# A change to a kernel

A Trainium2 kernel in raw Bass. Each change is traced through the code before it is run; then its result is given, and at the end why.

## The inputs

From the reference program:

~~~python
kernel_name = 'mk_cond_seq_d4_seqx_r8_fd9f0c'
~~~

The reference program's inputs, by name, type and shape:

~~~text
x: float32 [32, 32, 128]
condB_theta: float32 [32]
condB_phi: float32 [32]
itok_B_34_63: int32 [32]
fside_Bx16xSxS_0: float32 [32, 16, 32, 32]
itok_B_0_15: int32 [32]
condB_gatescore: float32 [32]
mask_Bx1xSxS_bk0: bool [32, 1, 32, 32]
L1_cond_W_ada: float32 [128, 256]
L1_cond_b_ada: float32 [256]
L1_cond_Wq: float32 [128, 128]
L1_cond_bq: float32 [128]
L1_cond_Wk: float32 [128, 128]
L1_cond_bk: float32 [128]
L1_cond_Wv: float32 [128, 128]
L1_cond_bv: float32 [128]
L1_cond_Wo: float32 [128, 128]
L1_cond_bo: float32 [128]
L1_cond_W1: float32 [128, 512]
L1_cond_b1: float32 [512]
L1_cond_W2: float32 [512, 128]
L1_cond_b2: float32 [128]
L1_cond_g2: float32 [128]
L1_cond_beta2: float32 [128]
L2_cond_down_W: float32 [32, 128]
L2_cond_down_b: float32 [32]
L2_cond_up_W: float32 [128, 32]
L2_cond_up_b: float32 [128]
L2_cond_expert_W: float32 [16, 32, 32]
L2_cond_expert_b: float32 [16, 32]
L2_cond_domain_emb: float32 [16, 32]
L2_cond_ln_gamma: float32 [128]
L2_cond_ln_beta: float32 [128]
L3_cond_Wq: float32 [128, 128]
L3_cond_bq: float32 [128]
L3_cond_Wk: float32 [128, 128]
L3_cond_bk: float32 [128]
L3_cond_Wv: float32 [128, 128]
L3_cond_bv: float32 [128]
L3_cond_Wo: float32 [128, 128]
L3_cond_bo: float32 [128]
L3_cond_W1: float32 [128, 512]
L3_cond_b1: float32 [512]
L3_cond_W2: float32 [512, 128]
L3_cond_b2: float32 [128]
L3_cond_gamma1: float32 [128]
L3_cond_beta1: float32 [128]
L3_cond_gamma2: float32 [128]
L3_cond_beta2: float32 [128]
~~~

## The kernel

This version passes the check below. Parts that the changes do not touch are left out, as marked.

~~~python
from contextlib import ExitStack
import numpy as np
import concourse.bass as bass
from concourse import mybir
F32 = mybir.dt.float32
BF16 = mybir.dt.bfloat16
I32 = mybir.dt.int32
U8 = mybir.dt.uint8
ALU = mybir.AluOpType
ACT = mybir.ActivationFunctionType
AX = mybir.AxisListType
B, S, D, F, H = 32, 32, 128, 512, 16
DH = D // H
P = 128
CHUNKS = 4
HB = B // CHUNKS
TOK = HB * S
TILES = TOK // P
# ... lines 19 to 26 stand in the diff
MAGIC = 12582912.0
TWO_PI_HI = 6.28125
# ... lines 29 to 35 stand in the diff
        row_sums10 context10 attn_out10 transposes_mid10 ffn_in_010 ffn_in_110 ffn_in_210 ffn_in_310
        ffn_out_a10 ffn_out_b10 ffn_out_c10 adapter_transposes20 bv_out30 adapter_down20 adapter_expert20
        adapter_up20 transposes_in30 project_k30 project_q30 scores30 project_v30 row_sums30 context30
        attn_out30 transposes_mid30 ffn_in_030 ffn_in_130 ffn_in_230 ffn_in_330 ffn_out_a30 ffn_out_b30
# ... lines 40 to 52 left out
        project_v33 row_sums33 context33 attn_out33 transposes_mid33 ffn_in_033 ffn_in_133 ffn_in_233
        ffn_in_333 ffn_out_a33 ffn_out_b33 ffn_out_c33""",
    "DVE": """
        rotate_sines10 rotate10 ada_scale00 ada_rows00 small_operands00 one_hot_domains00 out_bias10
        stats_in10 modulate10 spread_k10 add_bias10 peaks10 subtract_a10 transpose_probs10 normalise10
        middle10 norm_mid10 after_ffn10 out_bias30 adapter_bias20 adapter_out20 adapter_norm20
        stats_adapted30 norm_in30 spread_k30 peaks30 subtract_a30 subtract_b30 transpose_probs30 normalise30
        middle30 norm_mid30 after_ffn30 stats_in11 modulate11 spread_k11 add_bias11 peaks11 subtract_a11
        transpose_probs11 normalise11 middle11 norm_mid11 after_ffn11 adapter_bias21 adapter_out21
        adapter_norm21 stats_adapted31 norm_in31 spread_k31 peaks31 subtract_a31 subtract_b31
        transpose_probs31 normalise31 middle31 norm_mid31 after_ffn31 stats_in12 modulate12 spread_k12
        add_bias12 peaks12 subtract_a12 transpose_probs12 normalise12 middle12 norm_mid12 after_ffn12
        adapter_bias22 adapter_out22 adapter_norm22 stats_adapted32 norm_in32 spread_k32 peaks32
        subtract_a32 subtract_b32 transpose_probs32 normalise32 middle32 norm_mid32 after_ffn32 stats_in13
        modulate13 spread_k13 add_bias13 peaks13 subtract_a13 transpose_probs13 normalise13 middle13
        norm_mid13 after_ffn13 adapter_bias23 adapter_out23 adapter_norm23 stats_adapted33 norm_in33
# ... lines 69 to 84 stand in the diff
        rotate_sines11 rotate11 clear_v11 scale_mask11 rstd_in11 residual_in11 subtract_b11 rstd_mid11
        residual_mid11 adapter_residual21 adapter_rstd21 rstd_in31 residual_in31 rstd_mid31 residual_mid31
        gate_residual31 rotate_sines12 rotate12 clear_v12 scale_mask12 rstd_in12 residual_in12 subtract_b12
        rstd_mid12 residual_mid12 adapter_residual22 adapter_rstd22 rstd_in32 residual_in32 rstd_mid32
# ... lines 89 to 93 left out
for _name, _width in [("bq1", 1), ("bk1", 1), ("bv1", 1), ("g1", 1), ("beta1", 1), ("b11", FC),
                      ("bq3", 1), ("bk3", 1), ("bv3", 1), ("gin3", 1), ("bin3", 1), ("g3", 1),
                      ("beta3", 1), ("b13", FC), ("down_b", 1), ("down_wT", A)]:
    _at = sum(w for _, w in COLS.values())
    COLS[_name] = (_at, _width)
NCOLS = sum(w for _, w in COLS.values())
ROWS = ["ada_scale", "ada_shift", "bo1", "b21", "up_b", "ln_g", "ln_b", "bo3", "b23"]
CONSTS = {}
for _name, _width in [("ident", P), ("kspread", J), ("ones_diag", 32), ("causal", S),
                      ("freq", 1), ("turns", 1), ("phase", 1), ("to_tokens", P), ("expert_no", 1),
                      ("row_e", 1)]:
    _at = sum(w for _, w in CONSTS.values())
    CONSTS[_name] = (_at, _width)
NCONSTS = sum(w for _, w in CONSTS.values())
# ... lines 108 to 128 left out
def cond_seq(nc, x, fside, mask, cols, rows, consts, w_ada, w1, w3, experts, up_wT, scalars, steps,
             domains, out):
    with ExitStack() as ctx:
        def sb(name, shape, dt=F32):
            return ctx.enter_context(nc.sbuf_tensor(name, shape, dt))
        def sem(name):
            return ctx.enter_context(nc.semaphore(name))
        cols_sb = sb("cols_sb", [P, NCOLS])
        rows_sb = sb("rows_sb", [P, len(ROWS), D])
        const_sb = sb("const_sb", [P, NCONSTS])
        wada_sb = sb("wada_sb", [P, 2 * D])
        w_sb = {1: sb("w1_sb", [P, 5 * D + 2 * F]), 3: sb("w3_sb", [P, 5 * D + 2 * F])}
# ... lines 141 to 146 left out
        def col(name):
            at, width = COLS[name]
            return cols_sb[:, at:at + width]
        def row(name):
            return rows_sb[:, ROWS.index(name), :]
        def const(name, rows_=P):
            at, width = CONSTS[name]
            return const_sb[0:rows_, at:at + width]
        ident = const("ident")
        wq, wk, wv, wo, wf1, wf2, wo_turned = ({} for _ in range(7))
        for layer in (1, 3):
            w = w_sb[layer]
# ... lines 159 to 162 left out
        angle = sb("angle", [TB, B // TB, 8])
        turn = sb("turn", [TB, B // TB, 8])
        rot4 = sb("rot4", [TB, B // TB, 9])
        rot = sb("rot", [P, B // TB, 9])
        emb_e = sb("emb_e", [P, B])
        emb_t = sb("emb_t", [P, B])
        emb = sb("emb", [P, P])
        ada_seq = sb("ada_seq", [P, 2 * D])
        of_token = sb("of_token", [P, B, S])
        hot = sb("hot", [E + 1, 6, B])
        wselT = sb("wselT", [A, B, A])
# ... lines 174 to 180 stand in the diff
        def each(name, shape, dt=F32):
            return [sb(f"{name}_{c}", shape, dt) for c in range(CHUNKS)]
        xin = each("xin", [P, TILES, D])
        xrot = each("xrot", [P, TILES, D])
# ... lines 185 to 192 left out
        mv = each("mv", [P, TILES, 2])
        rstd = each("rstd", [P, TILES])
        feat = each("feat", [P, TOK])
        qT = each("qT", [P, TOK])
        ks = each("ks", [P, J, HB, S])
        vs = each("vs", [P, HB, J, 32])
        bias = sb("bias", [P, B, J, S])
        sc = each("sc", [P, HB, J, S])
        peak = each("peak", [P, HB, J])
        pt = each("pt", [P, HB, J, S])
        rsum = each("rsum", [P, TOK])
        ctxT = each("ctxT", [P, TOK])
        act = [k[:, :, :, :].rearrange("p j b s -> p (j b s)").rearrange("p (c n) -> p c n", c=FC) for k in ks]
        hid = [t[0:A, :] for t in ctxT]
        hid2 = [t[0:A, :] for t in rsum]
        ps = [ctx.enter_context(nc.psum_tensor(f"ps_{c}", [P, 4 * TOK], F32)) for c in range(CHUNKS)]
        def slot(c, i, width=TOK):
            return ps[c][:, i * TOK:i * TOK + width]
        def slot_tiles(c, i):
            return slot(c, i).rearrange("p (t n) -> p t n", t=TILES)
        (consts_in, cols_in, ada_rows_in, rows_in, wada_in, small_in, steps_in, up_in, expert_in,
         mask_in, out_done) = (
# ... lines 215 to 226 stand in the diff
            return [sem(f"{name}_{c}") for c in range(CHUNKS)]
        (mask_scaled, ada_made, modulated, transposed, feat_ready, stats_done, scale_made, normed, projected,
         k_spread, q_copied, v_spread, softmax_steps, subtracted, exped, prob_T, ctx_made,
         recip_made, ctx_ready, tokens_made, mid_ready, res_b_ready, mid_b_ready, ffn1_made, ffn_act, post_ready,
         adapter_made, down_act, adapter_steps) = (
            per_chunk(n) for n in ("mask_scaled", "ada_made", "modulated", "transposed", "feat_ready", "stats_done",
                                   "scale_made", "normed", "projected", "k_spread", "q_copied", "v_spread",
# ... lines 234 to 237 left out
        def upto(layer, count, each_layer):
            return (layer // 2) * each_layer + count
        TRANSPOSE = {"in1": 1, "mid1": 2, "adapter": 3, "in3": 4, "mid3": 5}
        PRODUCT = {"attn1": 1, "ffn1": 2, "up": 3, "attn3": 4, "ffn3": 5}
# ... lines 242 to 248 stand in the diff
            return ps[c][:, b0 * P:b1 * P].rearrange("p (n s) -> p n s", s=S)
        def peaks(c, b0=0, b1=HB):
            return peak[c][:, b0:b1, :].rearrange("p b j -> p (b j)").unsqueeze(2)\
                .to_broadcast([P, (b1 - b0) * J, S])
        LAST = CHUNKS - 1
        experts_ps, ebias_ps = ps[LAST][0:A, 0:A * B], ps[LAST][A:2 * A, 0:B]
        seq_ps = slot(2, 0)
        rot_ps, bo1_ps, bo3_ps = slot(1, 2, B // TB * 9), slot(1, 3, D), slot(0, 1, D)
        BANK = HB // 2
# ... lines 258 to 263 left out
        def _(sp):
            sp.dma_start(scalar_sb[:, :, :], scalars).then_inc(small_in, 16)
            sp.dma_start(const_sb[:, :], consts).then_inc(consts_in, 16)
            sp.dma_start(steps_sb[:, :], steps.partition_broadcast(P)).then_inc(steps_in, 16)
            sp.dma_start(xin[0][:, :, :], x[:, 0:TILES, :]).then_inc(x_in[0], 16)
# ... lines 269 to 283 stand in the diff
            for c in range(CHUNKS):
                sp.wait_ge(post_ready[c], 2 + TILES)
                dst = out.rearrange("(u b) s d -> (b s) u d", b=TB)[:, c * TILES:(c + 1) * TILES, :]
                sp.dma_start(dst, post[c][:, :, :]).then_inc(out_done, 16)
            sp.wait_ge(out_done, 16 * CHUNKS)
        @block.gpsimd
# ... lines 290 to 297 stand in the diff
            def scale_mask(layer, c):
                b0, b1 = c * HB, (c + 1) * HB
                pool.wait_ge(mask_in, 16 * G)
                pool.tensor_scalar(mask_b[:, b0:b1, :], mask_u8[:, b0:b1, :], MASKED, None,
                                   ALU.mult).then_inc(mask_scaled[c], 1)
            def add_row(dst, src, what):
                return pool.tensor_tensor(dst, src, what.unsqueeze(1).to_broadcast([P, TILES, D]), ALU.add)
# ... lines 305 to 311 left out
            def residual_mid(layer, c):
                pool.wait_ge(mid_ready[c], MIDDLE[f"mid{layer}"])
                pool.wait_ge(rows_in, 16)
                add_row(mid_b[c][:, :, :], mid[c][:, :, :], row(f"b2{layer}")).then_inc(mid_b_ready[c], 1)
            def gate_residual(layer, c):
                t0 = c * TILES
                gate = rot[:, t0:t0 + TILES, 8:9].to_broadcast([P, TILES, D])
                for n, (what, op) in enumerate([(res[c][:, :, :], ALU.subtract), (gate, ALU.mult),
                                                (res[c][:, :, :], ALU.add)]):
                    pool.wait_ge(mid_b_ready[c], upto(3, n + 1, 1))
# ... lines 322 to 329 left out
            def rotate_sines(layer, c):
                pool.wait_ge(x_in[min(c, 1)], 16 if c == 0 else 16 * (CHUNKS - 1))
                pool.wait_ge(rot_set, 1)
                t0 = c * TILES
                x5 = xin[c][:, :, :].rearrange("p t (i a f) -> p t i a f", a=2, f=2)
                sin_part = norm[c][:, :, :].rearrange("p t (i a f) -> p t i a f", a=2, f=2)
                s4 = rot[:, t0:t0 + TILES, 4:8].rearrange("p t (a f) -> p t a f", f=2)
                for i in range(2):
                    pool.tensor_tensor(sin_part[:, :, :, :, i], x5[:, :, :, :, 1 - i],
                                      s4[:, :, :, i].unsqueeze(2).to_broadcast([P, TILES, D // 4, 2]),
                                      ALU.mult).then_inc(modulated[c], 1)
            def rotate(layer, c):
                t0 = c * TILES
                x4 = xin[c][:, :, :].rearrange("p t (i f) -> p t i f", f=4)
                pool.tensor_tensor(xrot[c][:, :, :].rearrange("p t (i f) -> p t i f", f=4), x4,
                                  rot[:, t0:t0 + TILES, 0:4].unsqueeze(2).to_broadcast([P, TILES, D // 4, 4]),
                                  ALU.mult).then_inc(modulated[c], 1)
                pool.wait_ge(modulated[c], 3)
                pool.tensor_tensor(xrot[c][:, :, :], xrot[c][:, :, :], norm[c][:, :, :],
                                  ALU.add).then_inc(modulated[c], 1)
            run_steps("POOL", {
                "rotate_sines": rotate_sines, "rotate": rotate,
                "rstd_in": lambda layer, c: norm_scale(f"in{layer}", c), "clear_v": clear_v, "scale_mask": scale_mask,
                "residual_in": residual_in, "subtract_b": subtract_b,
                "rstd_mid": lambda layer, c: norm_scale(f"mid{layer}", c), "residual_mid": residual_mid,
                "gate_residual": gate_residual, "adapter_residual": adapter_residual,
# ... lines 356 to 376 stand in the diff
                    sca.preload_act_table_set("natural_log_exp_and_others")
                    tables[0] = "log_exp"
            log_exp_tables()
            def take_experts(layer, c):
                sca.wait_ge(sel_made, 1)
                sca.copy(wselT[:, :, :].rearrange("a b o -> a o b"),
                         experts_ps.rearrange("a (o b) -> a o b", b=B)).then_inc(sel_set, 1)
                sca.copy(ebias[:, :], ebias_ps).then_inc(sel_set, 1)
            def features(which, c, at_slot, affine=None):
                sca.wait_ge(transposed[c], TRANSPOSE[which])
                sca.wait_ge(cols_in, 16)
                if affine:
                    ins = sca.activation(feat[c][:, :], slot(c, at_slot), ACT.Identity, scale=col(affine[0]),
                                         bias=col(affine[1]))
                else:
                    ins = sca.activation(feat[c][:, :], slot(c, at_slot), ACT.Copy)
                ins.then_inc(feat_ready[c], 1)
            def features_in(layer, c):
# ... lines 395 to 400 stand in the diff
                sca.activation(qT[c][:, :], slot(c, 0), ACT.Identity, bias=col(f"bq{layer}")).then_inc(q_copied[c], 1)
            def spread_v(layer, c):
                sca.wait_ge(projected[c], upto(layer, 5, 5))
                sca.wait_ge(mask_scaled[c], 1)
                for g in range(G):
                    src = slot(c, 1)[g * 32:(g + 1) * 32, :].rearrange("p (n d) -> p n d", d=DH)
                    dst = vs[c][g * 32:(g + 1) * 32].rearrange("p b j f -> p (b j) f")
                    sca.copy(dst[:, :, g * DH:(g + 1) * DH], src).then_inc(v_spread[c], 1)
            def exps(layer, c):
                log_exp_tables()
                sca.wait_ge(softmax_steps[c], upto(layer, SOFTMAX_STEPS[layer], SOFTMAX_STEPS[1]))
                if layer == 1:
                    sca.wait_ge(subtracted[c], 1)
                sca.activation(rows_of(sc, c), rows_of(sc, c), ACT.Exp).then_inc(exped[c], 1)
            def recip(layer, c):
                log_exp_tables()
                sca.wait_ge(ctx_made[c], upto(layer, 1, 2))
                sca.activation(rsum[c][:, :], slot(c, 2), ACT.Ln).then_inc(recip_made[c], 1)
                sca.wait_ge(recip_made[c], upto(layer, 1, 2))
                sca.activation(rsum[c][:, :], rsum[c][:, :], ACT.Exp, scale=-1.0).then_inc(recip_made[c], 1)
            def gelu(layer, c, i):
                func = ACT.Gelu_apprx_sigmoid if layer == 1 else ACT.Gelu
                tables[0] = "gelu"
                sca.wait_ge(ffn1_made[c], upto(layer, 2 * (i // 2) + 2, FC))
                sca.activation(act[c][:, i, :], slot(c, i), func,
                               bias=col(f"b1{layer}")[:, i:i + 1]).then_inc(ffn_act[c], 1)
            def adapter_gelu(layer, c):
                sca.wait_ge(adapter_made[c], 1)
                tables[0] = "gelu"
                sca.activation(hid[c], slot(c, 0)[0:A, :], ACT.Gelu,
# ... lines 431 to 437 stand in the diff
                "adapter_features": lambda layer, c: features("adapter", c, 3), "adapter_gelu": adapter_gelu})
        @block.tensor
        def _(pe):
            def transpose_tiles(src, c, at_slot, tile_ready=None):
                for t in range(TILES):
                    if tile_ready:
# ... lines 444 to 454 stand in the diff
                      rot4[:, :, :].rearrange("p t c -> p (t c)"), start=True, stop=True).then_inc(rot_spread, 1)
            def choose_experts(layer, c):
                pe.wait_ge(expert_in, 48)
                pe.wait_ge(hot_set, 1)
                for o in range(A):
                    pe.matmul(experts_ps[:, o * B:(o + 1) * B], expert_sb[:, o * A:(o + 1) * A],
                              hot[:, 5, :], start=True, stop=True)
                pe.matmul(ebias_ps, expert_sb[0:E, A * A:A * A + A], hot[0:E, 5, :], start=True,
# ... lines 463 to 474 stand in the diff
                if layer == 1:
                    pe.wait_ge(rot_set, 1)
                else:
                    pe.wait_ge(post_ready[0], 1)
                pe.matmul(bo1_ps if layer == 1 else bo3_ps, col(f"bv{layer}").to_broadcast([P, P]), wo[layer], start=True,
# ... lines 480 to 486 stand in the diff
                    b0 = c * HB + t * TB
                    last = pe.matmul(ps[c][:, t * 2 * D:(t + 1) * 2 * D],
                                     of_token[:, b0:b0 + TB, :].rearrange("p b s -> p (b s)"),
                                     ada_seq[:, :], start=True, stop=True)
                last.then_inc(ada_made[c], 1)
            def transposes_in(layer, c):
                if layer == 1:
                    if c == 1:
                        pe.wait_ge(bo_set, 1)
                    transpose_tiles(res, c, 3, (modulated[c], 4 + TILES + 1))
# ... lines 497 to 507 stand in the diff
                pe.wait_ge(softmax_steps[c], 1 if layer == 1 else upto(3, 3, SOFTMAX_STEPS[1]))
                for b in range(HB):
                    for g in range(G):
                        at = 32 * group_in(g, b // BANK)
                        last = pe.matmul(slot(c, 1)[g * 32:(g + 1) * 32, b * 32:(b + 1) * 32],
                                         feat[c][:, b * S:(b + 1) * S], wv[layer][:, at:at + 32],
                                         start=True, stop=True)
                last.then_inc(projected[c], 1)
# ... lines 516 to 522 stand in the diff
                    if layer == 1:
                        b0 = c * HB + bank * BANK
                        masks = mask_b[:, b0:b0 + BANK, :].unsqueeze(2).to_broadcast([P, BANK, J, S])
                    else:
                        masks = causal_b[:, :].unsqueeze(1).to_broadcast([P, BANK * J, S])
                    for quadrant in range(G):
                        g = group_in(quadrant, bank)
                        rows_g, rows_out = slice(g * 32, (g + 1) * 32), slice(quadrant * 32, (quadrant + 1) * 32)
                        pe.matmul(ps[c][rows_out, bank * BANK * P:(bank + 1) * BANK * P], ident_b[rows_g, rows_g],
                                  masks[rows_g], start=True, stop=False)
                for i in range(BANK):
                    for bank in range(2):
                        b = bank * BANK + i
                        for quadrant in range(G):
                            g = group_in(quadrant, bank)
                            rows_g, rows_out = slice(g * 32, (g + 1) * 32), slice(quadrant * 32, (quadrant + 1) * 32)
                            last = pe.matmul(ps[c][rows_out, b * P:(b + 1) * P], qT[c][rows_g, b * S:(b + 1) * S],
                                             ks[c][rows_g, :, b, :], start=False, stop=(i == BANK - 1))
                        if i == BANK - 1:
                            last.then_inc(projected[c], 1)
            def row_sums(layer, c):
                pe.wait_ge(prob_T[c], upto(layer, 1, 1))
                for j in range(J):
                    last = pe.matmul(slot(c, 2)[32 * j:32 * j + 32, :], const("ones_diag"), pt[c][:, :, j, :],
                                     start=True, stop=True)
                last.then_inc(ctx_made[c], 1)
            def context(layer, c):
                pe.wait_ge(v_spread[c], upto(layer, J, J))
                for b in range(HB):
                    for j in range(J):
                        last = pe.matmul(slot(c, 0)[32 * j:32 * j + 32, b * S:(b + 1) * S],
                                         vs[c][:, b, j, :], pt[c][:, b, j, :], start=True, stop=True)
                last.then_inc(ctx_made[c], 1)
            def attn_out(layer, c):
                pe.wait_ge(ctx_ready[c], upto(layer, 1, 1))
                for t in range(TILES):
                    last = pe.matmul(slot(c, 3)[:, t * D:(t + 1) * D], ctxT[c][:, t * P:(t + 1) * P],
                                     (wo, wo_turned)[t * TB // BANK][layer], start=True, stop=True)
                last.then_inc(tokens_made[c], 1)
# ... lines 562 to 567 left out
            def ffn_out(layer, c, parts):
                for t, i in parts:
                    pe.wait_ge(ffn_act[c], upto(layer, max(i + 1, 2), FC))
                    last = pe.matmul(slot(c, 0)[:, t * D:(t + 1) * D], act[c][:, i, t * P:(t + 1) * P],
                                     wf2[layer][:, i, :], start=(i == 0), stop=(i == FC - 1))
                if parts[-1] == (TILES - 1, FC - 1):
                    last.then_inc(tokens_made[c], 1)
# ... lines 575 to 577 left out
            def adapter_down(layer, c):
                pe.wait_ge(feat_ready[c], TRANSPOSE["adapter"])
                pe.matmul(slot(c, 0)[0:A, :], col("down_wT"), feat[c][:, :], start=True, stop=True)\
                    .then_inc(adapter_made[c], 1)
            def adapter_expert(layer, c):
                pe.wait_ge(down_act[c], 1)
                for b in range(HB):
                    last = pe.matmul(slot(c, 2)[0:A, b * S:(b + 1) * S], wselT[:, c * HB + b, :],
                                     hid[c][:, b * S:(b + 1) * S], start=True, stop=True)
                last.then_inc(adapter_made[c], 1)
            def adapter_up(layer, c):
                pe.wait_ge(adapter_steps[c], 1)
                pe.wait_ge(up_in, 16)
                for t in range(TILES):
                    last = pe.matmul(slot(c, 0)[:, t * D:(t + 1) * D], hid2[c][:, t * P:(t + 1) * P], up_sb[:, :],
                                     start=True, stop=True)
                last.then_inc(tokens_made[c], 1)
# ... lines 595 to 607 left out
        def _(dve):
# ... lines 609 to 613 left out
            def reduce_angle(a, t, turns, phase):
                link(dve.tensor_scalar(t, a, 1 / (2 * np.pi), turns, ALU.mult, ALU.add))
                link(dve.tensor_scalar(t, t, MAGIC, None, ALU.add))
                link(dve.tensor_scalar(t, t, -MAGIC, None, ALU.add))
                link(dve.scalar_tensor_tensor(a, t, -TWO_PI_HI, a, ALU.mult, ALU.add))
# ... lines 619 to 625 stand in the diff
                src = scalar_sb[:, which, :]
                for i in (0, 1):
                    dve.tensor_scalar(angle[:, :, 2 * which + i], src, float(np.pi / 2), None, ALU.add)
                dve.tensor_copy(angle[:, :, 4 + 2 * which], src)
                last = dve.tensor_scalar(angle[:, :, 5 + 2 * which], src, -1.0, None, ALU.mult)
            link(last)
            reduce_angle(angle[:, :, :], turn[:, :, :], 0.0, 0.0).then_inc(angles_set, 1)
            dve.wait_ge(consts_in, 16)
            dve.wait_ge(steps_in, 16)
            link(dve.tensor_copy(emb_t[:, :], steps_sb[:, :]))
            link(dve.tensor_scalar(emb_e[:, :], emb_t[:, :], 40.0, const("freq"), ALU.mult, ALU.mult))
            reduce_angle(emb_e[:, :], emb_t[:, :], const("turns"), const("phase")).then_inc(emb_angle, 1)
            dve.wait_ge(rot_spread, 1)
            dve.tensor_copy(rot[:, :, :].rearrange("p t c -> p (t c)"), rot_ps).then_inc(rot_set, 1)
            def one_hot_domains(layer, c):
# ... lines 641 to 643 left out
                dve.tensor_tensor(hot[:, 3, :], hot[:, 0, :], hot[:, 2, :], ALU.is_equal)
                link(dve.tensor_scalar(hot[:, 1, :], hot[:, 2, :], const("expert_no", E + 1), None, ALU.is_equal))
                link(dve.scalar_tensor_tensor(hot[:, 4, :], hot[:, 1, :], const("row_e", E + 1), hot[:, 3, :],
                                              ALU.subtract, ALU.mult))
# ... lines 648 to 653 stand in the diff
                n = NORM[which] * STAT_STEPS
                for t in range(TILES):
                    if tile_ready:
                        dve.wait_ge(tile_ready[0], tile_ready[1] + t)
                    dve.bn_stats(stats[c][:, t, :], src[c][:, t, :]).then_inc(stats_done[c], 1)
# ... lines 659 to 668 stand in the diff
            def rotate_sines(layer, c):
                dve.wait_ge(x_in[min(c, 1)], 16 if c == 0 else 16 * (CHUNKS - 1))
                dve.wait_ge(rot_set, 1)
                t0 = c * TILES
                x5 = xin[c][:, :, :].rearrange("p t (i a f) -> p t i a f", a=2, f=2)
                sin_part = norm[c][:, :, :].rearrange("p t (i a f) -> p t i a f", a=2, f=2)
                s4 = rot[:, t0:t0 + TILES, 4:8].rearrange("p t (a f) -> p t a f", f=2)
                for i in range(2):
                    dve.tensor_tensor(sin_part[:, :, :, :, i], x5[:, :, :, :, 1 - i],
                                      s4[:, :, :, i].unsqueeze(2).to_broadcast([P, TILES, D // 4, 2]),
                                      ALU.mult).then_inc(modulated[c], 1)
            def rotate(layer, c):
                t0 = c * TILES
                x4 = xin[c][:, :, :].rearrange("p t (i f) -> p t i f", f=4)
                dve.tensor_tensor(xrot[c][:, :, :].rearrange("p t (i f) -> p t i f", f=4), x4,
                                  rot[:, t0:t0 + TILES, 0:4].unsqueeze(2).to_broadcast([P, TILES, D // 4, 4]),
                                  ALU.mult).then_inc(modulated[c], 1)
                dve.wait_ge(modulated[c], 3)
                dve.tensor_tensor(xrot[c][:, :, :], xrot[c][:, :, :], norm[c][:, :, :],
                                  ALU.add).then_inc(modulated[c], 1)
            def ada_scale(layer, c):
                dve.wait_ge(ada_rows_in, 16)
                link(dve.tensor_scalar(row("ada_scale"), row("ada_scale"), 1.0, None, ALU.add))
            def ada_rows(layer, c):
                dve.wait_ge(seq_made, 1)
                dve.tensor_tensor(ada_seq[:, :], seq_ps, rows_sb[:, 0:2, :].rearrange("p r n -> p (r n)"),
                                  ALU.add).then_inc(emb_set, 1)
            def stats_in1(layer, c):
                dve.wait_ge(modulated[c], 4)
# ... lines 698 to 704 stand in the diff
                                             ada[:, t, 0, :], ALU.subtract, ALU.mult).then_inc(modulated[c], 1)
                for t in range(TILES):
                    dve.wait_ge(modulated[c], 4 + t + 1)
                    dve.scalar_tensor_tensor(res[c][:, t, :], norm[c][:, t, :], rstd[c][:, t:t + 1],
                                             ada[:, t, 1, :], ALU.mult, ALU.add).then_inc(modulated[c], 1)
            def out_bias(layer, c):
                dve.wait_ge(bo_made, layer // 2 + 1)
                dve.wait_ge(rows_in, 16)
                if layer == 3:
                    dve.wait_ge(adapter_made[0], 2)
                dve.tensor_tensor(bo_all[:, layer // 2, :], bo1_ps if layer == 1 else bo3_ps, row(f"bo{layer}"),
                                  ALU.add).then_inc(bo_set, 1)
# ... lines 717 to 725 stand in the diff
                dve.wait_ge(bias_in[c], 16)
                for i, (b0, b1) in enumerate(banks):
                    dve.wait_ge(projected[c], 3 + i)
                    dve.tensor_tensor(rows_of(sc, c, b0, b1), score_rows(c, b0, b1),
                                      bias[:, c * HB + b0:c * HB + b1].rearrange("p b j s -> p (b j) s"),
                                      ALU.add).then_inc(softmax_steps[c], 1)
            def peaks_of(layer, c):
                for i, (b0, b1) in enumerate(banks):
                    if layer == 1:
                        dve.wait_ge(softmax_steps[c], i + 1)
                    else:
                        dve.wait_ge(projected[c], upto(3, 3 + i, 5))
# ... lines 738 to 740 left out
            def subtract_a(layer, c):
                bank = banks[0]
                dve.wait_ge(softmax_steps[c], 3 if layer == 1 else upto(3, 1, SOFTMAX_STEPS[1]))
                dve.tensor_tensor(rows_of(sc, c, *bank), rows_of(sc, c, *bank) if layer == 1 else score_rows(c, *bank),
                                  peaks(c, *bank), ALU.subtract).then_inc(softmax_steps[c], 1)
            def subtract_b(layer, c):
                bank = banks[1]
                dve.wait_ge(softmax_steps[c], upto(3, 2, SOFTMAX_STEPS[1]))
                dve.tensor_tensor(rows_of(sc, c, *bank), score_rows(c, *bank), peaks(c, *bank),
                                  ALU.subtract).then_inc(softmax_steps[c], 1)
            def transpose_probs(layer, c):
                dve.wait_ge(exped[c], upto(layer, 1, 1))
                dve.transpose(pt[c][:, :, :, :].rearrange("p b j s -> p (b j s)"),
                              sc[c][:, :, :, :].rearrange("p b j s -> p (b j s)")).then_inc(prob_T[c], 1)
            def normalise(layer, c):
                dve.wait_ge(ctx_made[c], upto(layer, 2, 2))
                dve.wait_ge(recip_made[c], upto(layer, 2, 2))
                dve.tensor_tensor(ctxT[c][:, :], slot(c, 0), rsum[c][:, :], ALU.mult).then_inc(ctx_ready[c], 1)
            def middle(layer, c):
                dve.wait_ge(tokens_made[c], PRODUCT[f"attn{layer}"])
                dve.wait_ge(res_b_ready[c], upto(layer, 1, 1))
                dve.tensor_tensor(mid[c][:, :, :], slot_tiles(c, 3), res_b[c][:, :, :],
                                  ALU.add).then_inc(mid_ready[c], 1)
# ... lines 764 to 767 left out
            def after_ffn(layer, c):
                dve.wait_ge(tokens_made[c], PRODUCT[f"ffn{layer}"])
                if layer == 1:
                    dve.wait_ge(mid_b_ready[c], 1)
                    dve.tensor_tensor(post[c][:, :, :], slot_tiles(c, 0), mid_b[c][:, :, :],
                                      ALU.add).then_inc(post_ready[c], 1)
                else:
                    dve.wait_ge(mid_b_ready[c], upto(3, 4, 1))
                    for t in range(TILES):
                        dve.scalar_tensor_tensor(post[c][:, t, :], slot_tiles(c, 0)[:, t, :],
                                                 rot[:, c * TILES + t, 8:9], mid_b[c][:, t, :], ALU.mult,
                                                 ALU.add).then_inc(post_ready[c], 1)
            def adapter_bias(layer, c):
                dve.wait_ge(adapter_made[c], 2)
                dve.tensor_tensor(hid2[c].rearrange("a (b s) -> a b s", b=HB),
                                  slot(c, 2)[0:A, :].rearrange("a (b s) -> a b s", b=HB),
                                  ebias[:, c * HB:(c + 1) * HB].unsqueeze(2).to_broadcast([A, HB, S]),
                                  ALU.add).then_inc(adapter_steps[c], 1)
            def adapter_out(layer, c):
                dve.wait_ge(tokens_made[c], PRODUCT["up"])
                dve.wait_ge(post_ready[c], 2)
                dve.tensor_tensor(mid[c][:, :, :], slot_tiles(c, 0), post_b[c][:, :, :],
                                  ALU.add).then_inc(mid_ready[c], 1)
# ... lines 791 to 797 stand in the diff
                for t in range(TILES):
                    dve.wait_ge(adapter_steps[c], 1 + t + 1)
                    dve.scalar_tensor_tensor(res[c][:, t, :], norm[c][:, t, :], rstd[c][:, t:t + 1],
                                             row("ln_b"), ALU.mult, ALU.add).then_inc(adapter_steps[c], 1)
# ... lines 802 to 805 left out
            run_steps("DVE", {
# ... lines 807 to 809 left out
                "spread_k": spread_k, "add_bias": add_bias, "peaks": peaks_of, "subtract_a": subtract_a,
# ... lines 811 to 814 left out
def kernel(**inputs):
# ... lines 816 to 836 left out
    fside = a["fside_Bx16xSxS_0"].reshape(B, G, J, S, S).transpose(3, 0, 1, 2, 4)
# ... lines 838 to 864 left out
~~~

## The check

Each version is built for the chip and then run in the instruction-level simulator with its race detector on. The run must end, and the outputs must be finite and agree with the reference within bounds. A version can fail by a data race, a semaphore race, a deadlock, NaN or inf, wrong values, a read of memory that it has not written, or a refusal by the build. The simulator fills memory that was never written with NaN and refuses most reads of bytes that still belong to an earlier tile.

## Change 1, to the kernel above

~~~diff
--- before.py
+++ after.py
@@ -19,8 +19,8 @@
 TB = P // S
 G = D // 32
 J = 32 // DH
+KD = J // 2
 FC = F // P
-NQKV = 3 * D
 A, E = 32, 16
 EPS = 1e-5
 MASKED = -1e30
@@ -29,7 +29,6 @@
 TWO_PI_LO = 2 * np.pi - TWO_PI_HI
 PI_BELOW = 3.1415925
 NSTAT = 6
-WARM_UP = (10, 4, 2)
 ORDER = {
     "PE": """
         bv_out10 choose_experts00 ada10 transposes_in10 project_k10 project_q10 scores10 project_v10
@@ -69,16 +68,18 @@
         spread_k33 peaks33 subtract_a33 subtract_b33 transpose_probs33 normalise33 middle33 norm_mid33
         after_ffn33""",
     "ACT": """
-        take_experts00 features_in10 copy_q10 exps10 spread_v10 recip10 features_mid10 gelu_010 gelu_110
-        gelu_210 gelu_310 adapter_features20 adapter_gelu20 features_in30 copy_q30 exps30 spread_v30 recip30
-        features_mid30 gelu_030 gelu_130 gelu_230 gelu_330 features_in11 copy_q11 exps11 spread_v11 recip11
-        features_mid11 gelu_011 gelu_111 gelu_211 gelu_311 adapter_features21 adapter_gelu21 features_in31
-        copy_q31 exps31 spread_v31 recip31 features_mid31 gelu_031 gelu_131 gelu_231 gelu_331 features_in12
-        copy_q12 exps12 spread_v12 recip12 features_mid12 gelu_012 gelu_112 gelu_212 gelu_312
-        adapter_features22 adapter_gelu22 features_in32 copy_q32 exps32 spread_v32 recip32 features_mid32
-        gelu_032 gelu_132 gelu_232 gelu_332 features_in13 copy_q13 exps13 spread_v13 recip13 features_mid13
-        gelu_013 gelu_113 gelu_213 gelu_313 adapter_features23 adapter_gelu23 features_in33 copy_q33 exps33
-        spread_v33 recip33 features_mid33 gelu_033 gelu_133 gelu_233 gelu_333""",
+        take_experts00 features_in10 spread_k_rest10 copy_q10 exps10 spread_v10 recip10 features_mid10
+        gelu_010 gelu_110 gelu_210 gelu_310 adapter_features20 adapter_gelu20 features_in30 spread_k_rest30
+        copy_q30 exps30 spread_v30 recip30 features_mid30 gelu_030 gelu_130 gelu_230 gelu_330 features_in11
+        spread_k_rest11 copy_q11 exps11 spread_v11 recip11 features_mid11 gelu_011 gelu_111 gelu_211
+        gelu_311 adapter_features21 adapter_gelu21 features_in31 spread_k_rest31 copy_q31 exps31 spread_v31
+        recip31 features_mid31 gelu_031 gelu_131 gelu_231 gelu_331 features_in12 spread_k_rest12 copy_q12
+        exps12 spread_v12 recip12 features_mid12 gelu_012 gelu_112 gelu_212 gelu_312 adapter_features22
+        adapter_gelu22 features_in32 spread_k_rest32 copy_q32 exps32 spread_v32 recip32 features_mid32
+        gelu_032 gelu_132 gelu_232 gelu_332 features_in13 spread_k_rest13 copy_q13 exps13 spread_v13 recip13
+        features_mid13 gelu_013 gelu_113 gelu_213 gelu_313 adapter_features23 adapter_gelu23 features_in33
+        spread_k_rest33 copy_q33 exps33 spread_v33 recip33 features_mid33 gelu_033 gelu_133 gelu_233
+        gelu_333""",
     "POOL": """
         clear_v10 scale_mask10 rstd_in10 residual_in10 subtract_b10 rstd_mid10 residual_mid10
         adapter_residual20 adapter_rstd20 rstd_in30 residual_in30 rstd_mid30 residual_mid30 gate_residual30
@@ -174,7 +175,7 @@
         ebias = sb("ebias", [A, B])
         bo_all = sb("bo_all", [P, 2, D])
         half_pow = sb("half_pow", [P, TILES])
-        warm = sb("warm", [P, 4 * P], BF16)
+        k_bias = sb("k_bias", [P, 2, J])
         mask_b = sb("mask_b", [P, B, S], BF16)
         ident_b = sb("ident_b", [P, P], BF16)
         causal_b = sb("causal_b", [P, S], BF16)
@@ -215,12 +216,11 @@
             sem(n) for n in ("consts_in", "cols_in", "ada_rows_in", "rows_in", "wada_in", "small_in",
                              "steps_in", "up_in", "expert_in", "mask_in", "out_done"))
         w_in = {1: sem("w1_in"), 3: sem("w3_in")}
-        wqkv_in = sem("wqkv_in")
         x_in = [sem("x_in_0"), sem("x_in_rest")]
         bias_in = [sem(f"bias_in_{c}") for c in range(CHUNKS)]
-        (pool_setup, warm_set, token_map_set, angles_set, sin_set, rot_spread, rot_set, emb_angle, emb_silu, emb_set,
+        (pool_setup, angles_set, sin_set, rot_spread, rot_set, emb_angle, emb_silu, emb_set,
          dve_steps, hot_set, sel_made, sel_set, bo_made, bo_set, small_set, seq_made) = (
-            sem(n) for n in ("pool_setup", "warm_set", "token_map_set", "angles_set", "sin_set", "rot_spread", "rot_set", "emb_angle",
+            sem(n) for n in ("pool_setup", "angles_set", "sin_set", "rot_spread", "rot_set", "emb_angle",
                              "emb_silu", "emb_set", "dve_steps", "hot_set", "sel_made",
                              "sel_set", "bo_made", "bo_set", "small_set", "seq_made"))
         def per_chunk(name):
@@ -242,7 +242,7 @@
         NORM = {"in1": 0, "mid1": 1, "adapter": 2, "in3": 3, "mid3": 4}
         NORMED = {"mid1": 1, "in3": 2, "mid3": 3}
         MIDDLE = {"mid1": 1, "adapter": 2, "mid3": 3}
-        STAT_STEPS = 2 * TILES + 1
+        STAT_STEPS = 2 * TILES
         def rows_of(tensor, c, b0=0, b1=HB):
             return tensor[c][:, b0:b1].rearrange("p b j s -> p (b j) s")
         def score_rows(c, b0=0, b1=HB):
@@ -269,15 +269,13 @@
             sp.dma_start(wada_sb[:, :], w_ada).then_inc(wada_in, 16)
             sp.dma_start(rows_sb[:, 0:2, :], rows[0:2, :].partition_broadcast(P)).then_inc(ada_rows_in, 16)
             sp.dma_start(cols_sb[:, :], cols).then_inc(cols_in, 16)
-            sp.dma_start(w_sb[1][:, 0:NQKV], w1[:, 0:NQKV]).then_inc(wqkv_in, 16)
+            sp.dma_start(w_sb[1][:, :], w1).then_inc(w_in[1], 16)
+            sp.dma_start(rows_sb[:, 2:, :], rows[2:, :].partition_broadcast(P)).then_inc(rows_in, 16)
+            for c in range(1, CHUNKS):
+                sp.dma_start(xin[c][:, :, :], x[:, c * TILES:(c + 1) * TILES, :]).then_inc(x_in[1], 16)
             for g in range(G):
                 sp.dma_start(mask_u8[g * S:(g + 1) * S, :, :], mask).then_inc(mask_in, 16)
-            for c in range(1, CHUNKS):
-                sp.dma_start(xin[c][:, :, :], x[:, c * TILES:(c + 1) * TILES, :]).then_inc(x_in[1], 16)
-            sp.dma_start(bias[:, 0:HB], fside[:, 0:HB]).then_inc(bias_in[0], 16)
-            sp.dma_start(w_sb[1][:, NQKV:], w1[:, NQKV:]).then_inc(w_in[1], 16)
-            sp.dma_start(rows_sb[:, 2:, :], rows[2:, :].partition_broadcast(P)).then_inc(rows_in, 16)
-            for c in range(1, CHUNKS):
+            for c in range(CHUNKS):
                 b0, b1 = c * HB, (c + 1) * HB
                 sp.dma_start(bias[:, b0:b1], fside[:, b0:b1]).then_inc(bias_in[c], 16)
             sp.dma_start(w_sb[3][:, :], w3).then_inc(w_in[3], 16)
@@ -290,8 +288,13 @@
         def _(pool):
             pool.memset(half_pow[:, :], -0.5).then_inc(pool_setup, 1)
             pool.memset(emb[:, B:P], 0.0).then_inc(pool_setup, 1)
+            pool.wait_ge(consts_in, 16)
+            pool.tensor_copy(of_token[:, :, :],
+                             ident[:, 0:B].unsqueeze(2).to_broadcast([P, B, S])).then_inc(pool_setup, 1)
             def norm_scale(which, c):
                 pool.wait_ge(stats_done[c], (NORM[which] + 1) * STAT_STEPS)
+                pool.tensor_scalar(rstd[c][:, :], mv[c][:, :, 1], EPS, 1.0, ALU.add, ALU.mult).then_inc(scale_made[c], 1)
+                pool.wait_ge(scale_made[c], 2 * NORM[which] + 1)
                 pool.tensor_tensor(rstd[c][:, :], rstd[c][:, :], half_pow[:, :], ALU.pow).then_inc(scale_made[c], 1)
             def clear_v(layer, c):
                 pool.memset(vs[c][:, :, :, :], 0.0).then_inc(mask_scaled[c], 1)
@@ -356,21 +359,19 @@
                 "adapter_rstd": lambda layer, c: norm_scale("adapter", c)})
         @block.scalar
         def _(sca):
+            sca.preload_act_table_set("silu_and_others")
+            sca.wait_ge(angles_set, 1)
+            sca.activation(rot4[:, :, 0:8], angle[:, :, :], ACT.Sin).then_inc(sin_set, 1)
+            sca.wait_ge(emb_angle, 1)
+            sca.activation(emb_t[:, :], emb_e[:, :], ACT.Sin).then_inc(sin_set, 1)
+            sca.wait_ge(sin_set, 2)
+            sca.activation(emb[:, 0:B], emb_t[:, :], ACT.Silu).then_inc(emb_silu, 1)
             sca.dma_start(domain_sb[:, :], domains.partition_broadcast(E + 1)).then_inc(expert_in, 16)
             sca.dma_start(expert_sb[0:E, :], experts).then_inc(expert_in, 16)
             at = CONSTS["ident"][0]
             sca.dma_start(expert_sb[E:E + 1, 0:A * A].rearrange("p (o a) -> p o a", o=A),
                           consts[0:A, at:at + A].unsqueeze(0)).then_inc(expert_in, 16)
             sca.dma_start(up_sb[:, :], up_wT).then_inc(up_in, 16)
-            sca.preload_act_table_set("silu_and_others")
-            sca.wait_ge(consts_in, 16)
-            sca.copy(of_token[:, :, :], ident[:, 0:B].unsqueeze(2).to_broadcast([P, B, S])).then_inc(token_map_set, 1)
-            sca.wait_ge(angles_set, 1)
-            sca.activation(rot4[:, :, 0:8], angle[:, :, :], ACT.Sin).then_inc(sin_set, 1)
-            sca.wait_ge(emb_angle, 1)
-            sca.activation(emb_t[:, :], emb_e[:, :], ACT.Sin).then_inc(sin_set, 1)
-            sca.wait_ge(sin_set, 2)
-            sca.activation(emb[:, 0:B], emb_t[:, :], ACT.Silu).then_inc(emb_silu, 1)
             tables = ["silu"]
             def log_exp_tables():
                 if tables[0] != "log_exp":
@@ -395,6 +396,13 @@
                 features(f"in{layer}", c, 3, ("gin3", "bin3") if layer == 3 else None)
             def features_mid(layer, c):
                 features(f"mid{layer}", c, 0, (f"g{layer}", f"beta{layer}"))
+            def spread_k_rest(layer, c):
+                sca.wait_ge(projected[c], upto(layer, 1, 5))
+                sca.wait_ge(small_set, 1)
+                for j in range(KD, J):
+                    sca.activation(ks[c][:, j].rearrange("p b s -> p (b s)"), slot(c, 2), ACT.Identity,
+                                   scale=const("kspread")[:, j:j + 1],
+                                   bias=k_bias[:, layer // 2, j:j + 1]).then_inc(q_copied[c], 1)
             def copy_q(layer, c):
                 sca.wait_ge(cols_in, 16)
                 sca.wait_ge(projected[c], upto(layer, 2, 5))
@@ -431,7 +439,7 @@
                                bias=col("down_b")[0:A, :]).then_inc(down_act[c], 1)
             run_steps("ACT", {
                 "take_experts": take_experts,
-                "features_in": features_in, "copy_q": copy_q, "spread_v": spread_v, "exps": exps, "recip": recip,
+                "features_in": features_in, "spread_k_rest": spread_k_rest, "copy_q": copy_q, "spread_v": spread_v, "exps": exps, "recip": recip,
                 "features_mid": features_mid, "gelu_0": lambda layer, c: gelu(layer, c, 0),
                 "gelu_1": lambda layer, c: gelu(layer, c, 1), "gelu_2": lambda layer, c: gelu(layer, c, 2),
                 "gelu_3": lambda layer, c: gelu(layer, c, 3),
@@ -444,11 +452,6 @@
                         pe.wait_ge(tile_ready[0], tile_ready[1] + t)
                     last = pe.transpose(slot(c, at_slot)[:, t * P:(t + 1) * P], src[c][:, t, :], ident)
                 last.then_inc(transposed[c], 1)
-            def keep_clock(count):
-                for _ in range(count):
-                    pe.matmul(ps[0][:, 2 * TOK:4 * TOK], warm[:, 0:P], warm[:, :], start=True, stop=True)
-            pe.wait_ge(warm_set, 1)
-            keep_clock(WARM_UP[0])
             pe.wait_ge(consts_in, 16)
             pe.wait_ge(sin_set, 1)
             pe.matmul(rot_ps, const("to_tokens", TB),
@@ -463,12 +466,10 @@
                           stop=False)
                 pe.matmul(ebias_ps, expert_sb[0:E, A * A + A:A * A + 2 * A], hot[0:E, 1, :],
                           start=False, stop=True).then_inc(sel_made, 1)
-            keep_clock(WARM_UP[1])
             pe.wait_ge(wada_in, 16)
             pe.wait_ge(emb_silu, 1)
-            pe.wait_ge(pool_setup, 2)
+            pe.wait_ge(pool_setup, 3)
             pe.matmul(seq_ps, emb[:, :], wada_sb[:, :], start=True, stop=True).then_inc(seq_made, 1)
-            keep_clock(WARM_UP[2])
             def bv_out(layer, c):
                 pe.wait_ge(w_in[layer], 16)
                 pe.wait_ge(cols_in, 16)
@@ -480,7 +481,6 @@
                           stop=True).then_inc(bo_made, 1)
             def ada(layer, c):
                 pe.wait_ge(emb_set, 1)
-                pe.wait_ge(token_map_set, 1)
                 if c == LAST:
                     pe.wait_ge(sel_set, 2)
                 for t in range(TILES):
@@ -497,11 +497,11 @@
                 else:
                     transpose_tiles(norm, c, 3, (normed[c], (NORMED["in3"] - 1) * TILES + 1))
             def project_k(layer, c):
-                pe.wait_ge(wqkv_in if layer == 1 else w_in[3], 16)
+                pe.wait_ge(w_in[layer], 16)
                 pe.wait_ge(feat_ready[c], TRANSPOSE[f"in{layer}"])
                 pe.matmul(slot(c, 2), wk[layer], feat[c][:, :], start=True, stop=True).then_inc(projected[c], 1)
             def project_q(layer, c):
-                pe.wait_ge(wqkv_in if layer == 1 else w_in[3], 16)
+                pe.wait_ge(w_in[layer], 16)
                 pe.wait_ge(feat_ready[c], TRANSPOSE[f"in{layer}"])
                 pe.matmul(slot(c, 0), wq[layer], feat[c][:, :], start=True, stop=True).then_inc(projected[c], 1)
             def project_v(layer, c):
@@ -516,7 +516,7 @@
             def scores(layer, c):
                 pe.wait_ge(small_set, 1)
                 pe.wait_ge(k_spread[c], upto(layer, 1, 1))
-                pe.wait_ge(q_copied[c], upto(layer, 1, 1))
+                pe.wait_ge(q_copied[c], upto(layer, J - KD + 1, J - KD + 1))
                 if layer == 1:
                     pe.wait_ge(mask_scaled[c], 2)
                 for bank in range(2):
@@ -619,7 +619,6 @@
                 link(dve.scalar_tensor_tensor(a, t, -float(TWO_PI_LO), a, ALU.mult, ALU.add))
                 link(dve.tensor_scalar(a, a, phase, PI_BELOW, ALU.add, ALU.min))
                 return dve.tensor_scalar(a, a, -PI_BELOW, None, ALU.max)
-            dve.memset(warm[:, :], 0.0).then_inc(warm_set, 1)
             dve.wait_ge(small_in, 16)
             link(dve.tensor_copy(rot4[:, :, 8], scalar_sb[:, 2, :]))
             for which in range(2):
@@ -648,6 +647,9 @@
                 dve.tensor_scalar(hot[:, 5, :], hot[:, 4, :], const("row_e", E + 1), None,
                                   ALU.add).then_inc(hot_set, 1)
             def small_operands(layer, c):
+                dve.wait_ge(cols_in, 16)
+                for i in range(2):
+                    dve.tensor_scalar(k_bias[:, i, :], const("kspread"), col(f"bk{1 + 2 * i}"), None, ALU.mult)
                 dve.tensor_copy(causal_b[:, :], const("causal"))
                 dve.tensor_copy(ident_b[:, :], ident).then_inc(small_set, 1)
             def norm_stats(which, c, src, tile_ready=None):
@@ -659,10 +661,8 @@
                 for t in range(TILES):
                     dve.wait_ge(stats_done[c], n + t + 1)
                     dve.bn_aggr(mv[c][:, t, :], stats[c][:, t, :]).then_inc(stats_done[c], 1)
-                dve.wait_ge(stats_done[c], n + 2 * TILES)
-                dve.tensor_scalar(rstd[c][:, :], mv[c][:, :, 1], EPS, None, ALU.add).then_inc(stats_done[c], 1)
             def norm_apply(which, c, src):
-                dve.wait_ge(scale_made[c], NORM[which] + 1)
+                dve.wait_ge(scale_made[c], 2 * (NORM[which] + 1))
                 for t in range(TILES):
                     dve.tensor_scalar(norm[c][:, t, :], src[c][:, t, :], mv[c][:, t, 0:1], rstd[c][:, t:t + 1],
                                       ALU.subtract, ALU.mult).then_inc(normed[c], 1)
@@ -698,7 +698,7 @@
                 norm_stats("in1", c, xrot)
             def modulate(layer, c):
                 dve.wait_ge(ada_made[c], 1)
-                dve.wait_ge(scale_made[c], NORM["in1"] + 1)
+                dve.wait_ge(scale_made[c], 2 * (NORM["in1"] + 1))
                 ada = ps[c][:, 0:2 * TOK].rearrange("p (t r n) -> p t r n", t=TILES, r=2)
                 for t in range(TILES):
                     dve.scalar_tensor_tensor(norm[c][:, t, :], xrot[c][:, t, :], mv[c][:, t, 0:1],
@@ -717,9 +717,9 @@
             def spread_k(layer, c):
                 dve.wait_ge(projected[c], upto(layer, 1, 5))
                 dve.wait_ge(cols_in, 16)
-                dve.scalar_tensor_tensor(ks[c][:, :, :, :].rearrange("p j b s -> p j (b s)"),
-                                         slot(c, 2).unsqueeze(1).to_broadcast([P, J, TOK]), col(f"bk{layer}"),
-                                         const("kspread").unsqueeze(2).to_broadcast([P, J, TOK]), ALU.add,
+                dve.scalar_tensor_tensor(ks[c][:, 0:KD].rearrange("p j b s -> p j (b s)"),
+                                         slot(c, 2).unsqueeze(1).to_broadcast([P, KD, TOK]), col(f"bk{layer}"),
+                                         const("kspread")[:, 0:KD].unsqueeze(2).to_broadcast([P, KD, TOK]), ALU.add,
                                          ALU.mult).then_inc(k_spread[c], 1)
             banks = [(0, BANK), (BANK, HB)]
             def add_bias(layer, c):
@@ -791,7 +791,7 @@
                 dve.wait_ge(mid_ready[c], MIDDLE["adapter"])
                 norm_stats("adapter", c, mid)
             def adapter_norm(layer, c):
-                dve.wait_ge(scale_made[c], NORM["adapter"] + 1)
+                dve.wait_ge(scale_made[c], 2 * (NORM["adapter"] + 1))
                 for t in range(TILES):
                     dve.scalar_tensor_tensor(norm[c][:, t, :], mid[c][:, t, :], mv[c][:, t, 0:1], row("ln_g"),
                                              ALU.subtract, ALU.mult).then_inc(adapter_steps[c], 1)
~~~

### Trace

1. Hunks in order.
- `KD = J // 2` is added; `NQKV` and `WARM_UP` go.
- ACT order gains `spread_k_rest` before each `copy_q`.
- `warm` is replaced by `k_bias` [P, 2, J].
- Semaphores `wqkv_in`, `warm_set`, `token_map_set` go.
- `STAT_STEPS` becomes 2*TILES.
- SP DMAs are merged and reordered.
- Pool writes `of_token` (`pool_setup` 3) and adds EPS in `norm_scale` (`scale_made` now 2 per norm).
- ACT issues its DMAs after the sine and Silu work.
- `spread_k_rest` writes `ks` for j = 2, 3 from PSUM slot 2.
- PE loses `keep_clock`, waits `pool_setup` 3 and `w_in`; `scores` has a new `q_copied` count.
- DVE loses the `warm` memset and the EPS step, makes `k_bias`, and spreads only half of `ks`.

2. Constants. DH = 128/16 = 8, J = 32/8 = 4, KD = 2, HB = 8, TOK = 256, TILES = 2. Each `ps[c]` is [128, 1024] fp32, 4 KiB per partition, so two 2 KiB banks: slots 0 and 1 in the first, slots 2 and 3 in the second.

3. Weights and inputs. The whole of w1 raises `w_in[1]` once to 16; `bv_out10`, `project_k` and `project_q` wait for 16. `bias_in[c]` gets one DMA for each c in 0..3 and `add_bias` waits 16. `x_in[1]` still gets three DMAs, 48, which matches `16 * (CHUNKS - 1)`; `mask_in` still gets G. Every load keeps its waiter.

4. `of_token`. Pool waits `consts_in`, copies SBUF to SBUF and raises `pool_setup` to 3. PE runs `pe.wait_ge(pool_setup, 3)` before the `seq_ps` matmul, and `ada` follows on the same queue, so the deleted `token_map_set` wait is covered. The memset of `emb[:, B:P]` is covered by the same count.

5. Removed warm-up. Only `keep_clock` read `warm`. Later groups open with `start=True`, so no accumulation depended on its PSUM contents.

6. ACT start. Could moving the DMAs after Silu close a cycle? ACT waits `angles_set` and `emb_angle`; DVE raises both before it waits `rot_spread`. PE needs `sin_set` 1 and `emb_silu` from ACT, neither behind `expert_in`. `choose_experts` waits `expert_in` later, after ACT has passed Silu and issued those DMAs. There is no cycle in the printed lines.

7. Norm counts. `norm_stats` makes 2 `bn_stats` and 2 `bn_aggr` increments: 4 per norm. Norm 0: n = 0, aggregates wait 1 and 2, Pool waits 4. Norm 2: n = 8, Pool waits 12. Norm 4: n = 16, Pool waits 20. `scale_made`: the EPS step brings 1, 5, 9 for norms 0, 2, 4, the pow brings 2, 6, 10; the waits are `2 * NORM + 1` and `2 * (NORM + 1)`. All three DVE consumers were altered.

8. Does Pool overwrite `rstd` or lose `mv` too early? Pool writes `rstd` only after the next norm's DVE statistics, which stand behind the DVE readers of the old value in the strict-FIFO DVE queue. DVE rewrites `mv` only after its own wait for the pow, which follows Pool's read. Both hazards are closed.

9. `k_bias`. DVE waits `cols_in`, having waited `consts_in` earlier, and writes `kspread * bk1` and `kspread * bk3`. The later `ident_b` copy raises `small_set`; ACT waits for 1. Index `layer // 2` gives 0 and 1. ACT computes `kspread*k + kspread*bk`, equal to `(k + bk) * kspread`. Scale and bias are [P, 1] SBUF operands, legal for ACTIVATE.

10. `q_copied`. Layer 1: two spread increments plus `copy_q` give 3; `scores` waits `upto(1, 3, 3)` = 3. Layer 3: 6 against 6. All come from ACT, so 3 means both of ACT's spread writes (j = 2, 3) and q. `k_spread` stays one per layer. Hence PE sees all four j.

11. `act` aliases `ks`. In layer 3 ACT writes `ks` after `projected` 6, which comes from `project_k3`, behind layer 1's `ffn_out` on PE. Matmuls complete in program order, so the old readers are done.

12. PSUM access of the split. DVE: `dve.wait_ge(projected[c], upto(layer, 1, 5))`, then it reads `slot(c, 2)`. ACT: `sca.wait_ge(projected[c], upto(layer, 1, 5))`, `small_set`, then it reads `slot(c, 2)` twice. For c = 0, layer 1 both wait for `projected[0]` = 1; layer 3, both for 6; c = 3 likewise. Are the two ordered? ACT does not wait for `k_spread`, and DVE does not wait for `q_copied`. The first joint wait is in `scores`, after both. `small_set` is raised earlier in the DVE order than `spread_k10`, so it does not separate them either.

13. Both read all 128 partitions, columns 512 to 767 of `ps[c]`: the same bank in all four quadrants. The PSUM page of the Trainium skill states that ScalarE and VectorE reading one bank × quadrant together raise `PSUM_COLLISION`, reads against reads included, with mostly wrong data. The DVE read covers KD*TOK = 512 elements, the ACT reads 256 each, and one increment releases both, so overlap is very likely.

14. Is this order kept elsewhere? `out_bias` for layer 3 waits `adapter_made[0]` 2 before DVE reads `bo3_ps`, slot 1 of `ps[0]`. Value 1 would cover `adapter_down`'s write of slot 0; value 2 follows `down_act`, hence the ACT read of slot 0 in the same bank. So that code separates an ACT read from a DVE read of one bank. `spread_k_rest` has no such line. Whether the race detector reports read against read is not shown by any printed line.

15. PE meanwhile writes slot 0 in `project_q`, the other bank. `scores` writes slot 2's bank only after both counts, so no write races with the new read.

16. Weighing. Counts, values, aliasing and queue order close. The one open place is the unordered ACT and DVE read of the slot 2 bank, met first at chunk 0, layer 1. A PSUM bank conflict is the forecast; the remaining chance of a pass rests on a detector that ignores pairs of reads.

Verdict before the run: it fails with a data race (chance of passing: 36 in 100).

### Result

The version failed with a data race.

~~~text
PsumBankConflict: PSUM bank conflict (core 0): DVE READ(ps_0) and the earlier Activation READ(ps_0) both use PSUM bank 1, partitions 0-31, and nothing orders them: the earlier instruction is Activation instruction #11 and engine DVE is only synchronized with Activation instructions through #10.
Prior Instruction I-311 : ACT Activation wait:S[small_set]>=1 out=[dt.float32@ks_0_set+512:[[1024, 128], [1, 256]]] in=[dt.float32@ps_0_set+512:[[1024, 128], [1, 256]], dt.float32@k_bias_set+2:[[8, 128], [1, 1]], dt.float32@const_sb_set+130:[[329, 128], [1, 1]], 0] func=ActivationFunctionType.Identity  update:S[q_copied_0]++1
Current Instruction I-2080 : DVE TensorScalarPtr wait:S[cols_in]>=16 out=[dt.float32@ks_0_set:[[1024, 128], [1, 512]]] in=[dt.float32@ps_0_set+512:[[1024, 128], [0, 2], [1, 256]], dt.float32@cols_sb_set+1:[[53, 128], [1, 1]], dt.float32@const_sb_set+128:[[329, 128], [1, 2], [0, 256]]] op0=AluOpType.add reverse0=False op1=AluOpType.mult reverse1=False apply_transpose=False is_tensor_scalar_addr=False is_scalar_tensor_tensor=True is_tensor_tensor_scan=False negate_second_output=False  update:S[k_spread_0]++1
~~~

## Trying a fix

Steps 12 and 13 found this: the message's bank 1 of `ps_0` is slot 2, I-311 is the `j = 2` ACTIVATE in `spread_k_rest`, and I-2080 is `spread_k`. ACT must wait for `k_spread`, which DVE already raises when its read completes.

~~~diff
--- before.py
+++ after.py
@@ -399,4 +399,5 @@
             def spread_k_rest(layer, c):
                 sca.wait_ge(projected[c], upto(layer, 1, 5))
+                sca.wait_ge(k_spread[c], upto(layer, 1, 1))
                 sca.wait_ge(small_set, 1)
                 for j in range(KD, J):
~~~

`k_spread` reaches 1 in layer 1 and 2 in layer 3, so each ACT read follows the DVE read of its bank. DVE needs nothing from `spread_k_rest` before `spread_k`, so no cycle arises in the printed order. The next increment comes from the same queue, after the counted one. Later DVE reads of that bank follow `scores`, which waits for `q_copied`. A second fault that the conflict hid is the remaining risk. Chance of passing: 88 in 100.

The patched version passed the check.

The run confirms that the one added wait removes the reported conflict; the patched version was not run on a chip. The patch cures the fault: ACT now reads `slot(c, 2)` only after the DVE read has completed, and reads of one bank and quadrant by two engines need some such order. It gives up the overlap of the two halves of the spread, while the split itself and the rest of the change stay. The old `projected` wait in `spread_k_rest` is now implied. Bank 1 of `ps_0` holds slots 2 and 3; the two reported reads lie in slot 2.

## Why change 1 failed

The deciding rule comes from the conflict report and the PSUM page of the Trainium skill: two engines that use one bank and quadrant at the same time collide, two reads included. The page measures error status 1004 and mostly wrong data, so overlapping reads would harm a chip run too (not run).

In the passing kernel DVE alone read slot 2 at that point. ACT's earlier read of slot 3, in the same bank, was ordered through `feat_ready` and `project_k`.

The trace in hindsight. Steps 12 and 13 decided it, and both hold. The counts of steps 3, 4, 7 and 10 agree when recounted. Step 5 says "Only `keep_clock` read `warm`", which rests partly on left-out lines. The first run settles the doubt of steps 14 and 16: the detector does report a pair of reads. The trace named no second fault, and the patched version showed none.

To carry over. When two of TensorE, ScalarE and VectorE use the same PSUM bank and quadrant, at the same columns or at others, look for an order between them, direct or through another engine, even if both only read. A shared producer wait alone does not give one.
